# A change to a kernel

A Trainium2 kernel in raw Bass. Each change is traced through the code before it is run; then its result is given, and at the end why.

## The inputs

From the reference program:

~~~python
kernel_name = 'mk_xattn_seq_d1_seqx_r4_fa4a87'
_drawn_inputs = setup_inputs
def setup_inputs(seed: int=0):
    np.random.seed(seed)
    _w = jnp.asarray
    def _rec_inputs():
        import jax
        import jax.numpy as jnp
        _rk = jax.random.key(seed)
        x = -0.000125 + 0.9999 * jax.random.normal(jax.random.fold_in(_rk, 1), (16, 128, 1024), jnp.float32)
        _lenS = 128 - jax.random.randint(jax.random.fold_in(_rk, 7), (16,), 0, max(1, 128 // 4) + 1, jnp.int32)
        _lenS2 = 128 - jax.random.randint(jax.random.fold_in(_rk, 8), (16,), 0, max(1, 128 // 4) + 1, jnp.int32)
        _ctx_4096P = jax.random.normal(jax.random.fold_in(_rk, 11), (16, 16, 1024), jnp.float32)
        _ctx_4096c = jax.random.dirichlet(jax.random.fold_in(_rk, 511), 0.3 * jnp.ones((16,), jnp.float32), (16, 128))
        _ctx_4096t = jnp.einsum('bsk,bkd->bsd', _ctx_4096c, _ctx_4096P)
        _ctx_4096t = _ctx_4096t * jax.lax.rsqrt(jnp.mean(jnp.square(_ctx_4096t)) + 1e-12) * 0.953939
        ctx_4096 = -1.52775e-05 + 0.999936 * (_ctx_4096t + 0.3 * jax.random.normal(jax.random.fold_in(_rk, 611), (16, 128, 1024), jnp.float32))
        return (x, ctx_4096)
    x, ctx_4096 = _rec_inputs()
    def _L0_xattn_setup():
        import jax, jax.numpy as jnp
        import numpy as np
        B, C, N, H = (16, 128, 1024, 8)
        key = jax.random.key(seed)
        ks = jax.random.split(key, 10)
        s = 0.02
        return {'rgb_emb': jax.random.normal(ks[0], (B, C, N), jnp.float32), 'geo_emb': jax.random.normal(ks[1], (B, C, N), jnp.float32), 'wq_rgb': jax.random.normal(ks[2], (C, C), jnp.float32) * s, 'wk_rgb': jax.random.normal(ks[3], (C, C), jnp.float32) * s, 'wv_rgb': jax.random.normal(ks[4], (C, C), jnp.float32) * s, 'wq_point': jax.random.normal(ks[5], (C, C), jnp.float32) * s, 'wk_point': jax.random.normal(ks[6], (C, C), jnp.float32) * s, 'wv_point': jax.random.normal(ks[7], (C, C), jnp.float32) * s, 'proj_r2p': jax.random.normal(ks[8], (C, C), jnp.float32) * s, 'proj_p2r': jax.random.normal(ks[9], (C, C), jnp.float32) * s}
    _L0_xattn_all = _L0_xattn_setup()
    _L0_xattn_in = {k: v for k, v in _L0_xattn_all.items() if k in ('wq_rgb', 'wk_rgb', 'wv_rgb', 'wq_point', 'wk_point', 'wv_point', 'proj_r2p', 'proj_p2r')}
    del _L0_xattn_all
    return {'x': x, 'ctx_4096': ctx_4096, 'L0_xattn_wq_rgb': _L0_xattn_in['wq_rgb'], 'L0_xattn_wk_rgb': _L0_xattn_in['wk_rgb'], 'L0_xattn_wv_rgb': _L0_xattn_in['wv_rgb'], 'L0_xattn_wq_point': _L0_xattn_in['wq_point'], 'L0_xattn_wk_point': _L0_xattn_in['wk_point'], 'L0_xattn_wv_point': _L0_xattn_in['wv_point'], 'L0_xattn_proj_r2p': _L0_xattn_in['proj_r2p'], 'L0_xattn_proj_p2r': _L0_xattn_in['proj_p2r']}
def setup_inputs(seed=0):
    import zlib
    import numpy as np
    out = dict(_drawn_inputs(seed))
    spreads = {}
    factors = {'L0_xattn_wq_rgb': 8.0,
     'L0_xattn_wk_rgb': 8.0,
     'L0_xattn_wv_rgb': 5.733,
     'L0_xattn_wq_point': 8.0,
     'L0_xattn_wk_point': 8.0,
     'L0_xattn_wv_point': 6.041,
     'L0_xattn_proj_r2p': 5.559,
     'L0_xattn_proj_p2r': 5.836}
    for name, (base, spread) in spreads.items():
        noise = np.random.default_rng([zlib.crc32(name.encode()), seed]).standard_normal(out[name].shape)
        drawn = base * np.exp(spread * noise) if base else spread * noise
        out[name] = jnp.asarray(drawn.astype(out[name].dtype))
    for name, factor in factors.items():
        out[name] = (out[name] * factor).astype(out[name].dtype)
    return out
~~~

## The kernel

This version passes the check below. Lines that stand in the diff are not repeated here, as marked.

~~~python
from contextlib import ExitStack
import concourse.bass as bass
from concourse import mybir
F32 = mybir.dt.float32
F32R = mybir.dt.float32r
ALU = mybir.AluOpType
ACT = mybir.ActivationFunctionType
P = 128
HEADS = 8
# ... lines 10 to 21 stand in the diff
    SCALE = float(D) ** -0.5
# ... lines 23 to 29 stand in the diff
        def psum(name, shape):
            return stack.enter_context(nc.psum_tensor(name, shape, F32))
        def sem(name):
            return stack.enter_context(nc.semaphore(name))
        xz = sb("xz", [P, PAIRS, 2, N])
# ... lines 35 to 46 stand in the diff
        uv = sb("uv", [P, 2, P])
        scores = sb("scores", [P, 2, P])
        min_neg = sb("min_neg", [P, 2])
        row_sum = sb("row_sum", [P, 2])
        row_inv = sb("row_inv", [P, 2])
        probs = sb("probs", [P, 2, P])
        y_sb = sb("y_sb", [P, 2, P])
        t_hi = sb("t_hi", [P, 2, P], F32R)
        t_lo = sb("t_lo", [P, 2, P], F32R)
        w_sb = sb("w_sb", [P, 8, P])
        wu_hi = sb("wu_hi", [P, 2, P], F32R)
        wu_lo = sb("wu_lo", [P, 2, P], F32R)
        warm = sb("warm", [P, P], mybir.dt.bfloat16)
# ... lines 60 to 83 stand in the diff
        wu_loaded = sem("wu_loaded")
        warm_ready = sem("warm_ready")
        wu_hi_ready = sem("wu_hi_ready")
# ... lines 87 to 94 stand in the diff
        uv_done = sem("uv_done")
        uv_copied = sem("uv_copied")
        s_done = sem("s_done")
        s_masked = sem("s_masked")
        exp_done = sem("exp_done")
        inv_done = sem("inv_done")
        probs_ready = sem("probs_ready")
        y_done = sem("y_done")
        y_copied = sem("y_copied")
        t_done = sem("t_done")
        t_summed = sem("t_summed")
        t_hi_ready = sem("t_hi_ready")
# ... lines 107 to 123 stand in the diff
            nc.gpsimd.memset(ident2[:, :, :], 0.0).then_inc(ident_ready, 1)
            pool.wait_ge(ident_ready, 1)
            nc.gpsimd.affine_select(out=ident2[:, :, :], in_=ident2[:, :, :], compare_op=ALU.not_equal, fill=1.0,
                                    base=0, pattern=[[0, 2], [-1, P]], channel_multiplier=1).then_inc(ident_ready, 1)
            nc.gpsimd.memset(head_mask[:, :], 0.0).then_inc(mask_ready, 1)
            pool.wait_ge(mask_ready, 1)
            mask = head_mask[:, :].rearrange("p (h d) -> p h d", h=HEADS)
            nc.gpsimd.affine_select(out=mask, in_=mask, compare_op=ALU.is_ge, fill=OFF_HEAD, base=0,
                                    pattern=[[-D, HEADS], [0, D]], channel_multiplier=1).then_inc(mask_ready, 1)
# ... lines 133 to 179 stand in the diff
                sp.dma_start(out[B - 1][:, cols], out_sb[:, (B - 1) % OUT_SLOTS, cols]).then_inc(last_stored[half], 16)
            for s in range(OUT_SLOTS):
                sp.wait_ge(out_stored[s], 16 * len(range(s, B - 1, OUT_SLOTS)))
            for half in range(2):
# ... lines 184 to 195 stand in the diff
                    cols = slice(t * TILE, (t + 1) * TILE)
                    last = nc.tensor.matmul(gram_ps, xt[:, b % 2, cols], gt[:, b % 2, cols], start=(t == 0),
# ... lines 198 to 221 stand in the diff
                    else:
                        pe.wait_ge(uv_copied, s)
# ... lines 224 to 232 stand in the diff
                    else:
                        pe.wait_ge(s_masked, 2 * s)
# ... lines 235 to 387 stand in the diff
    from concourse import mybir as _mybir
    from concourse.bass_utils import run_bass_kernel_spmd as _run
    w = {name[len("L0_xattn_"):]: _np.asarray(a) for name, a in inputs.items() if name.startswith("L0_xattn_")}
    packed = [w["wq_rgb"].T, w["wk_rgb"].T, w["wk_point"].T, w["wq_point"].T, w["proj_p2r"].T, w["proj_r2p"].T,
              w["wv_point"], w["wv_rgb"]]
    arrays = {
        "in_x_dram": _np.ascontiguousarray(inputs["x"]),
        "in_ctx_dram": _np.ascontiguousarray(inputs["ctx_4096"]),
        "in_weights_dram": _np.ascontiguousarray(_np.stack(packed, axis=1)),
    }
    nc = _bacc.Bacc("TRN2", target_bir_lowering=False, num_devices=1)
    args = [nc.dram_tensor(name, a.shape, _mybir.dt.from_np(a.dtype), kind="ExternalInput").ap()
            for name, a in arrays.items()]
    out = nc.dram_tensor("out_0_dram", arrays["in_x_dram"].shape, _mybir.dt.float32, kind="ExternalOutput").ap()
    bass_cross_channel_attention(nc, *args, out)
    r = _run(nc, [arrays], core_ids=[0])
    return r.results[0]["out_0_dram"]
~~~

## The check

Each version is built for the chip and then run in the instruction-level simulator with its race detector on. The run must end, and the outputs must be finite and agree with the reference within bounds. A version can fail by a data race, a semaphore race, a deadlock, NaN or inf, wrong values, a read of memory that it has not written, or a refusal by the build. The simulator fills memory that was never written with NaN and refuses most reads of bytes that still belong to an earlier tile.

## Change 1, to the kernel above

~~~diff
--- before.py
+++ after.py
@@ -10,12 +10,14 @@
 TILE = 128
 BANK = 512
 QUAD = 32
-SLOTS = 4
+RAW_SLOTS = 6
+SPLIT_SLOTS = 3
+OUT_SLOTS = 3
 PAIRS = 2
-OUT_SLOTS = 4
 OFF_HEAD = -3.0e38
 WARM = 56
 WQR, WKR, WKP, WQP, PP, PR, WVP, WVR = range(8)
+VECTOR_PAIRS = ((3, 4), (5, 6), (8, 9), (11, 12), (13, 14))
 def bass_cross_channel_attention(nc: bass.Bass, x, ctx, weights, out):
     B, C, N = x.shape
     D = C // HEADS
@@ -23,7 +25,9 @@
     HALF = N // 2
     TILES = N // TILE
     QUADS = P // QUAD
-    assert C == P and HALF == BANK and B % (2 * PAIRS) == 0 and B >= 2 * SLOTS
+    on_vector = [b for pair in VECTOR_PAIRS for b in pair]
+    on_tensor = [b for b in range(B) if b not in on_vector]
+    assert C == P and HALF == BANK and B == 16 and on_tensor[0] == 0
     with ExitStack() as stack:
         def sb(name, shape, dt=F32):
             return stack.enter_context(nc.sbuf_tensor(name, shape, dt))
@@ -35,12 +39,12 @@
         gz = sb("gz", [P, PAIRS, 2, N])
         xt = sb("xt", [P, 2, N])
         gt = sb("gt", [P, 2, N])
-        x_raw = sb("x_raw", [P, SLOTS, N])
-        g_raw = sb("g_raw", [P, SLOTS, N])
-        x_hi = sb("x_hi", [P, SLOTS, N], F32R)
-        x_lo = sb("x_lo", [P, SLOTS, N], F32R)
-        g_hi = sb("g_hi", [P, SLOTS, N], F32R)
-        g_lo = sb("g_lo", [P, SLOTS, N], F32R)
+        x_raw = sb("x_raw", [P, RAW_SLOTS, N])
+        g_raw = sb("g_raw", [P, RAW_SLOTS, N])
+        x_hi = sb("x_hi", [P, SPLIT_SLOTS, N], F32R)
+        x_lo = sb("x_lo", [P, SPLIT_SLOTS, N], F32R)
+        g_hi = sb("g_hi", [P, SPLIT_SLOTS, N], F32R)
+        g_lo = sb("g_lo", [P, SPLIT_SLOTS, N], F32R)
         out_sb = sb("out_sb", [P, OUT_SLOTS, N])
         gram_hi = sb("gram_hi", [P, P], F32R)
         gram_lo = sb("gram_lo", [P, P], F32R)
@@ -60,24 +64,24 @@
         ident2 = sb("ident2", [P, 2, P])
         head_mask = sb("head_mask", [P, P])
         out_ps = psum("out_ps", [P, N])
+        xt_ps = psum("xt_ps", [P, BANK])
+        gt_ps = psum("gt_ps", [P, BANK])
         gram_bank = psum("gram_bank", [P, BANK])
-        uv_bank = psum("uv_bank", [P, BANK])
-        s_bank = psum("s_bank", [P, BANK])
-        exp_bank = psum("exp_bank", [P, BANK])
-        y_bank = psum("y_bank", [P, BANK])
+        ue_bank = psum("ue_bank", [P, BANK])
+        sy_bank = psum("sy_bank", [P, BANK])
         t_bank = psum("t_bank", [P, BANK])
         gram_ps = gram_bank[:, 0:P]
-        uv_ps = uv_bank[:, 0:2 * P]
-        s_ps = s_bank[:, 0:2 * P]
-        exp_ps = exp_bank[:, 0:2 * P]
-        y_ps = y_bank[:, 0:2 * P]
+        uv_ps = ue_bank[:, 0:2 * P]
+        exp_ps = ue_bank[:, 2 * P:4 * P]
+        s_ps = sy_bank[:, 0:2 * P]
+        y_ps = sy_bank[:, 2 * P:4 * P]
         t_ps = t_bank[:, 0:2 * P]
-        xz_first = sem("xz_first")
-        gz_first = sem("gz_first")
+        x_first = sem("x_first")
+        g_first = sem("g_first")
         xz_loaded = [sem(f"xz_loaded{s}") for s in range(PAIRS)]
         gz_loaded = [sem(f"gz_loaded{s}") for s in range(PAIRS)]
-        x_loaded = [sem(f"x_loaded{s}") for s in range(SLOTS)]
-        g_loaded = [sem(f"g_loaded{s}") for s in range(SLOTS)]
+        x_loaded = [sem(f"x_loaded{s}") for s in range(RAW_SLOTS)]
+        g_loaded = [sem(f"g_loaded{s}") for s in range(RAW_SLOTS)]
         out_stored = [sem(f"out_stored{s}") for s in range(OUT_SLOTS)]
         last_stored = [sem(f"last_stored{half}") for half in range(2)]
         w_loaded = sem("w_loaded")
@@ -87,8 +91,11 @@
         wu_lo_ready = sem("wu_lo_ready")
         ident_ready = sem("ident_ready")
         mask_ready = sem("mask_ready")
+        xt_done = sem("xt_done")
+        gt_done = sem("gt_done")
+        xt_copied = sem("xt_copied")
         xt_turned = sem("xt_turned")
-        gt_turned = sem("gt_turned")
+        gt_ready = sem("gt_ready")
         gram_done = sem("gram_done")
         gram_hi_ready = sem("gram_hi_ready")
         gram_lo_ready = sem("gram_lo_ready")
@@ -107,17 +114,28 @@
         t_lo_ready = sem("t_lo_ready")
         x_hi_ready = sem("x_hi_ready")
         g_hi_ready = sem("g_hi_ready")
-        lo_ready = sem("lo_ready")
+        x_lo_ready = sem("x_lo_ready")
+        g_lo_ready = sem("g_lo_ready")
         half_done = sem("half_done")
         half_copied = sem("half_copied")
         x_turn = x.rearrange("b (a k) (q m) -> q k (b a) m", a=QUADS, q=QUADS)
         g_turn = ctx.rearrange("b (a k) (q m) -> q k (b a) m", a=QUADS, q=QUADS)
-        def load_turned(eng, src, dst, done, first, count, quads):
-            pair, at = first // 2 % PAIRS, first % 2
+        def load_turned(eng, src, dst, loaded, pair, quads):
+            first = VECTOR_PAIRS[pair][0]
             for q in quads:
-                into = dst[q * QUAD:(q + 1) * QUAD, pair, at:at + count, :]
+                into = dst[q * QUAD:(q + 1) * QUAD, pair % PAIRS, :, :]
                 eng.dma_start(into.rearrange("p e (a m) -> p (e a) m", a=QUADS),
-                              src[q][:, QUADS * first:QUADS * (first + count), :]).then_inc(done, 16)
+                              src[q][:, QUADS * first:QUADS * (first + 2), :]).then_inc(loaded[pair % PAIRS], 16)
+        def pair_turned(eng, pair):
+            eng.wait_ge(xt_turned, 4 * pair + 4)
+            eng.wait_ge(gt_ready, 2 * VECTOR_PAIRS[pair][1] + 2)
+        def x_turned_half(eng, b, half):
+            if b in on_vector:
+                eng.wait_ge(xt_turned, 2 * on_vector.index(b) + 1 + half)
+            else:
+                eng.wait_ge(xt_copied, 2 * on_tensor.index(b) + 1 + half)
+        def plain_loaded(eng, b, loaded):
+            eng.wait_ge(loaded[b % RAW_SLOTS], 16 * (b // RAW_SLOTS) + 16)
         block = stack.enter_context(nc.Block())
         @block.gpsimd
         def _(pool):
@@ -133,47 +151,53 @@
             pool.wait_ge(mask_ready, 2)
             nc.gpsimd.affine_select(out=mask, in_=mask, compare_op=ALU.is_ge, fill=OFF_HEAD, base=D - 1,
                                     pattern=[[D, HEADS], [0, D]], channel_multiplier=-1).then_inc(mask_ready, 1)
-            def split_lo(b, raw, hi, lo, hi_ready):
-                slot = b % SLOTS
-                pool.wait_ge(hi_ready, b + 1)
-                if b >= SLOTS:
-                    pool.wait_ge(half_done, 2 * (b - SLOTS) + 2)
-                nc.gpsimd.tensor_tensor(lo[:, slot, :], raw[:, slot, :], hi[:, slot, :].bitcast(F32),
-                                        ALU.subtract).then_inc(lo_ready, 1)
             for b in range(B):
-                split_lo(b, x_raw, x_hi, x_lo, x_hi_ready)
-                split_lo(b, g_raw, g_hi, g_lo, g_hi_ready)
+                raw_slot, slot = b % RAW_SLOTS, b % SPLIT_SLOTS
+                if b >= SPLIT_SLOTS:
+                    pool.wait_ge(half_done, 2 * (b - SPLIT_SLOTS) + 2)
+                pool.wait_ge(x_hi_ready, b + 1)
+                nc.gpsimd.tensor_tensor(x_lo[:, slot, :], x_raw[:, raw_slot, :], x_hi[:, slot, :].bitcast(F32),
+                                        ALU.subtract).then_inc(x_lo_ready, 1)
+                pool.wait_ge(g_hi_ready, b + 1)
+                nc.gpsimd.tensor_tensor(g_lo[:, slot, :], g_raw[:, raw_slot, :], g_hi[:, slot, :].bitcast(F32),
+                                        ALU.subtract).then_inc(g_lo_ready, 1)
         @block.sync
         def _(sp):
             def load_plain(b):
-                slot = b % SLOTS
+                slot = b % RAW_SLOTS
                 sp.dma_start(x_raw[:, slot, :], x[b]).then_inc(x_loaded[slot], 16)
                 sp.dma_start(g_raw[:, slot, :], ctx[b]).then_inc(g_loaded[slot], 16)
             def store(b):
                 sp.wait_ge(half_copied, 2 * b + 2)
                 sp.dma_start(out[b], out_sb[:, b % OUT_SLOTS, :]).then_inc(out_stored[b % OUT_SLOTS], 16)
-            load_turned(sp, x_turn, xz, xz_first, 0, 1, (0, 2, 1, 3))
-            load_turned(sp, g_turn, gz, gz_first, 0, 1, (0, 2, 1, 3))
+            first, second = slice(0, HALF), slice(HALF, N)
+            sp.dma_start(x_raw[:, 0, first], x[0][:, first]).then_inc(x_first, 16)
+            sp.dma_start(g_raw[:, 0, first], ctx[0][:, first]).then_inc(g_first, 16)
+            sp.dma_start(x_raw[:, 0, second], x[0][:, second]).then_inc(x_loaded[0], 16)
+            sp.dma_start(g_raw[:, 0, second], ctx[0][:, second]).then_inc(g_loaded[0], 16)
+            load_plain(1)
             sp.dma_start(w_sb[:, WQR:WKR + 1, :], weights[:, WQR:WKR + 1, :]).then_inc(wu_loaded, 16)
-            load_turned(sp, x_turn, xz, xz_loaded[0], 1, 1, (0, 2, 1, 3))
-            load_turned(sp, g_turn, gz, gz_loaded[0], 1, 1, (0, 2, 1, 3))
-            load_plain(0)
+            load_plain(2)
             sp.dma_start(w_sb[:, WKP:, :], weights[:, WKP:, :]).then_inc(w_loaded, 16)
-            load_turned(sp, x_turn, xz, xz_loaded[1], 2, 2, (0, 2, 1, 3))
-            load_turned(sp, g_turn, gz, gz_loaded[1], 2, 2, (0, 2, 1, 3))
-            for b in range(1, SLOTS):
-                load_plain(b)
-            for i in range(2, B + 4):
-                if i % 2 == 0 and i + 2 < B:
-                    sp.wait_ge(xt_turned, 2 * i)
-                    sp.wait_ge(gt_turned, 2 * i)
-                    load_turned(sp, x_turn, xz, xz_loaded[(i + 2) // 2 % PAIRS], i + 2, 2, (0, 2, 1, 3))
-                    load_turned(sp, g_turn, gz, gz_loaded[(i + 2) // 2 % PAIRS], i + 2, 2, (0, 2, 1, 3))
-                if 0 <= i - 4 < B - 1:
+            load_turned(sp, x_turn, xz, xz_loaded, 0, (0, 1))
+            load_turned(sp, g_turn, gz, gz_loaded, 0, (0, 1))
+            load_plain(3)
+            load_turned(sp, x_turn, xz, xz_loaded, 1, (0, 1))
+            load_turned(sp, g_turn, gz, gz_loaded, 1, (0, 1))
+            load_plain(4)
+            load_plain(5)
+            for i in range(3, B + 3):
+                for pair in range(PAIRS, len(VECTOR_PAIRS)):
+                    if i == VECTOR_PAIRS[pair - PAIRS][1] + 1:
+                        pair_turned(sp, pair - PAIRS)
+                        load_turned(sp, x_turn, xz, xz_loaded, pair, (0, 1))
+                        load_turned(sp, g_turn, gz, gz_loaded, pair, (0, 1))
+                if i + 3 < B:
+                    sp.wait_ge(x_lo_ready, i - 2)
+                    sp.wait_ge(g_lo_ready, i - 2)
+                    load_plain(i + 3)
+                if i >= 4:
                     store(i - 4)
-                if i >= 3 and i + 1 < B:
-                    sp.wait_ge(lo_ready, 2 * (i - 3) + 2)
-                    load_plain(i + 1)
             for half in range(2):
                 sp.wait_ge(half_copied, 2 * B - 1 + half)
                 cols = slice(half * HALF, (half + 1) * HALF)
@@ -184,12 +208,27 @@
                 sp.wait_ge(last_stored[half], 16)
         @block.tensor
         def _(pe):
-            pe.wait_ge(warm_ready, 1)
-            for _ in range(WARM):
-                nc.tensor.matmul(out_ps[:, 0:P], warm[:, :], warm[:, :], start=True, stop=True)
+            def turn(b, half, raw, first_loaded, loaded, ps, done):
+                if b == 0 and half == 0:
+                    pe.wait_ge(first_loaded, 16)
+                else:
+                    plain_loaded(pe, b, loaded)
+                for t in range(TILES // 2):
+                    cols = slice(half * HALF + t * TILE, half * HALF + (t + 1) * TILE)
+                    last = nc.tensor.transpose(ps[:, t * TILE:(t + 1) * TILE], raw[:, b % RAW_SLOTS, cols],
+                                               ident2[:, 0, :])
+                last.then_inc(done, 1)
+            def turn_half(b, half):
+                n = on_tensor.index(b)
+                if n or half:
+                    pe.wait_ge(xt_copied, 2 * n + half)
+                turn(b, half, x_raw, x_first, x_loaded, xt_ps, xt_done)
+                if n or half:
+                    pe.wait_ge(gt_ready, 2 * b + 1 if half else 2 * on_tensor[n - 1] + 2)
+                turn(b, half, g_raw, g_first, g_loaded, gt_ps, gt_done)
             def gram_half(b, half):
-                pe.wait_ge(xt_turned, 2 * b + 1 + half)
-                pe.wait_ge(gt_turned, 2 * b + 1 + half)
+                x_turned_half(pe, b, half)
+                pe.wait_ge(gt_ready, 2 * b + 1 + half)
                 if half == 0 and b >= 1:
                     pe.wait_ge(gram_lo_ready, b)
                 for t in range(half * TILES // 2, (half + 1) * TILES // 2):
@@ -198,24 +237,33 @@
                                             stop=(t == TILES - 1))
                 if half == 1:
                     last.then_inc(gram_done, 1)
-            def last_parts(b, half, first, end):
-                slot = b % SLOTS
+            def last_half(b, half):
+                slot = b % SPLIT_SLOTS
                 cols = slice(half * HALF, (half + 1) * HALF)
-                parts = [(t_hi, 0, x_hi), (t_hi, 0, x_lo), (t_hi, 1, g_hi), (t_hi, 1, g_lo), (t_lo, 0, x_hi), (t_lo, 1, g_hi)]
-                if first == 0 and b >= 1:
+                parts = [(t_hi, 0, x_hi), (t_hi, 1, g_hi), (t_hi, 0, x_lo), (t_hi, 1, g_lo), (t_lo, 0, x_hi), (t_lo, 1, g_hi)]
+                if half == 0:
+                    pe.wait_ge(t_hi_ready, b + 1)
+                if b >= 1:
                     pe.wait_ge(half_copied, 2 * (b - 1) + 1 + half)
-                for n in range(first, end):
-                    w, which, moving = parts[n]
+                for n, (w, which, moving) in enumerate(parts):
+                    if half == 0 and n == 2:
+                        pe.wait_ge(x_lo_ready, b + 1)
+                        pe.wait_ge(g_lo_ready, b + 1)
                     if half == 0 and n == 4:
                         pe.wait_ge(t_lo_ready, b + 1)
                     last = nc.tensor.matmul(out_ps[:, cols], w[:, which, :], moving[:, slot, cols], start=(n == 0),
                                             stop=(n == len(parts) - 1))
-                if end == len(parts):
-                    last.then_inc(half_done, 1)
-            for i in range(1, B + 3):
-                g, s, l = i - 1, i - 2, i - 3
-                gram_on, small_on, last_on = g < B, 0 <= s < B, 0 <= l < B
-                if small_on:
+                last.then_inc(half_done, 1)
+            pe.wait_ge(warm_ready, 1)
+            for _ in range(WARM):
+                nc.tensor.matmul(out_ps[:, 0:P], warm[:, :], warm[:, :], start=True, stop=True)
+            pe.wait_ge(ident_ready, 2)
+            for i in range(B + 4):
+                g, s, y, l = i - 1, i - 2, i - 3, i - 4
+                if l >= 0:
+                    last_half(l, 0)
+                    last_half(l, 1)
+                if 0 <= s < B:
                     pe.wait_ge(gram_lo_ready, s + 1)
                     if s == 0:
                         pe.wait_ge(wu_lo_ready, 1)
@@ -224,9 +272,30 @@
                     nc.tensor.matmul(uv_ps, gram_hi[:, :], wu_hi[:, :, :], start=True, stop=False)
                     nc.tensor.matmul(uv_ps, gram_hi[:, :], wu_lo[:, :, :], start=False, stop=False)
                     nc.tensor.matmul(uv_ps, gram_lo[:, :], wu_hi[:, :, :], start=False, stop=True).then_inc(uv_done, 1)
-                if gram_on:
+                if i in on_tensor:
+                    turn_half(i, 0)
+                if 0 <= y < B:
+                    if y >= 1:
+                        pe.wait_ge(y_copied, y)
+                    pe.wait_ge(probs_ready, y + 1)
+                    for a, wv in enumerate((WVP, WVR)):
+                        last = nc.tensor.matmul(y_ps[:, a * P:(a + 1) * P], probs[:, a, :], w_sb[:, wv, :],
+                                                start=True, stop=True)
+                    last.then_inc(y_done, 1)
+                if 0 <= g < B:
                     gram_half(g, 0)
-                if small_on:
+                if 0 <= y < B:
+                    pe.wait_ge(y_copied, y + 1)
+                    if y >= 1:
+                        pe.wait_ge(t_lo_ready, y)
+                    nc.tensor.matmul(t_ps[:, 0:P], y_sb[:, 1, :], w_sb[:, PR, :], start=True, stop=True)
+                    nc.tensor.matmul(t_ps[:, P:2 * P], y_sb[:, 0, :], w_sb[:, PP, :], start=True,
+                                     stop=True).then_inc(t_done, 1)
+                if i in on_tensor:
+                    turn_half(i, 1)
+                if 0 <= g < B:
+                    gram_half(g, 1)
+                if 0 <= s < B:
                     pe.wait_ge(uv_copied, s + 1)
                     if s == 0:
                         pe.wait_ge(w_loaded, 16)
@@ -235,153 +304,149 @@
                     nc.tensor.matmul(s_ps[:, 0:P], uv[:, 0, :], w_sb[:, WKP, :], start=True, stop=True)
                     nc.tensor.matmul(s_ps[:, P:2 * P], w_sb[:, WQP, :], uv[:, 1, :], start=True,
                                      stop=True).then_inc(s_done, 1)
-                if last_on:
-                    pe.wait_ge(t_hi_ready, l + 1)
-                    pe.wait_ge(lo_ready, 2 * l + 2)
-                    last_parts(l, 0, 0, 6)
-                if gram_on:
-                    gram_half(g, 1)
-                if last_on:
-                    last_parts(l, 1, 0, 2)
-                if small_on:
-                    if s >= 1:
-                        pe.wait_ge(y_copied, s)
-                    pe.wait_ge(probs_ready, s + 1)
-                    for a, wv in enumerate((WVP, WVR)):
-                        last = nc.tensor.matmul(y_ps[:, a * P:(a + 1) * P], probs[:, a, :], w_sb[:, wv, :],
-                                                start=True, stop=True)
-                    last.then_inc(y_done, 1)
-                if last_on:
-                    last_parts(l, 1, 2, 6)
-                if small_on:
-                    pe.wait_ge(y_copied, s + 1)
-                    if s >= 1:
-                        pe.wait_ge(t_lo_ready, s)
-                    nc.tensor.matmul(t_ps[:, 0:P], y_sb[:, 1, :], w_sb[:, PR, :], start=True, stop=True)
-                    nc.tensor.matmul(t_ps[:, P:2 * P], y_sb[:, 0, :], w_sb[:, PP, :], start=True,
-                                     stop=True).then_inc(t_done, 1)
         @block.scalar
         def _(act):
             def split_hi(b, raw, loaded, hi, hi_ready):
-                slot = b % SLOTS
-                act.wait_ge(loaded[slot], 16 * (b // SLOTS) + 16)
-                if b >= SLOTS:
-                    act.wait_ge(half_done, 2 * (b - SLOTS) + 2)
-                nc.scalar.copy(hi[:, slot, :], raw[:, slot, :]).then_inc(hi_ready, 1)
+                plain_loaded(act, b, loaded)
+                if b == 0:
+                    act.wait_ge(x_first, 16)
+                    act.wait_ge(g_first, 16)
+                if b >= SPLIT_SLOTS:
+                    act.wait_ge(half_done, 2 * (b - SPLIT_SLOTS) + 2)
+                nc.scalar.copy(hi[:, b % SPLIT_SLOTS, :], raw[:, b % RAW_SLOTS, :]).then_inc(hi_ready, 1)
             def evacuate(b, half):
                 act.wait_ge(half_done, 2 * b + 1 + half)
                 if half == 0 and b >= OUT_SLOTS:
                     act.wait_ge(out_stored[b % OUT_SLOTS], 16 * (b // OUT_SLOTS))
                 cols = slice(half * HALF, (half + 1) * HALF)
                 nc.scalar.copy(out_sb[:, b % OUT_SLOTS, cols], out_ps[:, cols]).then_inc(half_copied, 1)
-            act.wait_ge(wu_loaded, 16)
-            nc.scalar.copy(wu_hi[:, :, :], w_sb[:, WQR:WKR + 1, :]).then_inc(wu_hi_ready, 1)
-            for i in range(1, B + 4):
-                g, s, l, e = i - 1, i - 2, i - 3, i - 4
-                gram_on, small_on, last_on, out_on = g < B, 0 <= s < B, 0 <= l < B, 0 <= e < B
-                if out_on:
-                    evacuate(e, 1)
-                if small_on:
+            def copy_xt(b, half):
+                act.wait_ge(xt_done, 2 * on_tensor.index(b) + 1 + half)
+                if b >= 2:
+                    act.wait_ge(gram_done, b - 1)
+                nc.scalar.copy(xt[:, b % 2, half * HALF:(half + 1) * HALF], xt_ps[:, :]).then_inc(xt_copied, 1)
+            for i in range(B + 4):
+                s, y, l = i - 2, i - 3, i - 4
+                for pair in range(len(VECTOR_PAIRS)):
+                    if i == (1 + pair if pair < PAIRS else VECTOR_PAIRS[pair - PAIRS][1] + 1):
+                        if pair >= PAIRS:
+                            pair_turned(act, pair - PAIRS)
+                        load_turned(act, x_turn, xz, xz_loaded, pair, (2, 3))
+                if 0 <= s < B:
+                    act.wait_ge(gram_done, s + 1)
+                    if s >= 1:
+                        act.wait_ge(uv_done, s)
+                    nc.scalar.copy(gram_hi[:, :], gram_ps).then_inc(gram_hi_ready, 1)
+                if 0 <= y < B:
+                    if y >= 1:
+                        act.wait_ge(probs_ready, y)
+                    for a in range(2):
+                        act.wait_ge(s_masked, 2 * y + 1 + a)
+                        nc.scalar.activation(exp_ps[:, a * P:(a + 1) * P], scores[:, a, :], ACT.Exp,
+                                             bias=min_neg[:, a:a + 1], scale=-1.0,
+                                             accum_out=row_sum[:, a:a + 1]).then_inc(exp_done, 1)
+                if 0 <= s < B:
+                    split_hi(s, x_raw, x_loaded, x_hi, x_hi_ready)
+                if l >= 0:
+                    evacuate(l, 0)
+                for pair in range(len(VECTOR_PAIRS)):
+                    if i == (1 + pair if pair < PAIRS else VECTOR_PAIRS[pair - PAIRS][1] + 1):
+                        load_turned(act, g_turn, gz, gz_loaded, pair, (2, 3))
+                if l >= 0:
+                    evacuate(l, 1)
+                if 0 <= s < B:
                     act.wait_ge(uv_done, s + 1)
                     if s >= 1:
                         act.wait_ge(s_done, s)
                     nc.scalar.copy(uv[:, :, :], uv_ps.rearrange("p (a c) -> p a c", a=2)).then_inc(uv_copied, 1)
-                if last_on:
-                    act.wait_ge(t_summed, l + 1)
-                    if l >= 1:
-                        act.wait_ge(half_done, 2 * l)
+                if i in on_tensor:
+                    copy_xt(i, 0)
+                if i == 0:
+                    act.wait_ge(wu_loaded, 16)
+                    nc.scalar.copy(wu_hi[:, :, :], w_sb[:, WQR:WKR + 1, :]).then_inc(wu_hi_ready, 1)
+                if 0 <= s < B:
+                    split_hi(s, g_raw, g_loaded, g_hi, g_hi_ready)
+                if 0 <= y < B:
+                    act.wait_ge(t_summed, y + 1)
+                    if y >= 1:
+                        act.wait_ge(half_done, 2 * y)
                     nc.scalar.copy(t_hi[:, :, :], t_ps.rearrange("p (a c) -> p a c", a=2)).then_inc(t_hi_ready, 1)
-                if gram_on:
-                    split_hi(g, x_raw, x_loaded, x_hi, x_hi_ready)
-                if small_on:
-                    if s >= 1:
-                        act.wait_ge(probs_ready, s)
-                    for a in range(2):
-                        act.wait_ge(s_masked, 2 * s + 1 + a)
-                        nc.scalar.activation(exp_ps[:, a * P:(a + 1) * P], scores[:, a, :], ACT.Exp,
-                                             bias=min_neg[:, a:a + 1], scale=-1.0,
-                                             accum_out=row_sum[:, a:a + 1]).then_inc(exp_done, 1)
-                if last_on:
-                    evacuate(l, 0)
-                if gram_on:
-                    act.wait_ge(gram_done, g + 1)
-                    if g >= 1:
-                        act.wait_ge(uv_done, g)
-                    nc.scalar.copy(gram_hi[:, :], gram_ps).then_inc(gram_hi_ready, 1)
-                    split_hi(g, g_raw, g_loaded, g_hi, g_hi_ready)
+                if i in on_tensor:
+                    copy_xt(i, 1)
         @block.vector
         def _(dve):
-            def turn_half(b, half, src, first_loaded, loaded, dst, turned):
-                pair = b // 2 % PAIRS
-                if b == 0:
-                    dve.wait_ge(first_loaded, 64)
-                elif b == 1:
-                    dve.wait_ge(loaded[0], 64)
-                else:
-                    dve.wait_ge(loaded[pair], 64 * (b // 2 // PAIRS) + 64)
-                if b >= 2:
-                    dve.wait_ge(gram_done, b - 1)
-                blocks = src[:, pair, b % 2, :].rearrange("p (a j i) -> p j a i", a=QUADS, i=QUAD)
+            def turn_half(b, half, src, loaded, dst, turned):
+                n = on_vector.index(b)
+                pair, at = n // 2, n % 2
+                dve.wait_ge(loaded[pair % PAIRS], 64 * (pair // PAIRS) + 64)
+                dve.wait_ge(gram_done, b - 1)
+                blocks = src[:, pair % PAIRS, at, :].rearrange("p (a j i) -> p j a i", a=QUADS, i=QUAD)
                 first = half * TILES // 2
                 cols = slice(half * HALF, (half + 1) * HALF)
                 nc.vector.transpose(dst[:, b % 2, cols].rearrange("p (j a k) -> p j a k", a=QUADS, k=QUAD),
                                     blocks[:, first:first + TILES // 2, :, :]).then_inc(turned, 1)
+            def copy_gt(b, half):
+                dve.wait_ge(gt_done, 2 * on_tensor.index(b) + 1 + half)
+                if b >= 2:
+                    dve.wait_ge(gram_done, b - 1)
+                nc.vector.tensor_copy(gt[:, b % 2, half * HALF:(half + 1) * HALF], gt_ps[:, :]).then_inc(gt_ready, 1)
             nc.vector.memset(warm[:, :], 0.0).then_inc(warm_ready, 1)
+            dve.wait_ge(ident_ready, 2)
+            dve.wait_ge(mask_ready, 3)
+            t_both = t_ps.rearrange("p (a c) -> p a c", a=2)
             for i in range(B + 3):
-                g, s, l = i - 1, i - 2, i - 3
-                turn_on, gram_on, small_on, last_on = i < B, 0 <= g < B, 0 <= s < B, 0 <= l < B
-                if last_on:
-                    if l == 0:
-                        dve.wait_ge(ident_ready, 2)
-                    dve.wait_ge(t_done, l + 1)
-                    t_both = t_ps.rearrange("p (a c) -> p a c", a=2)
-                    nc.vector.tensor_tensor(t_both, t_both, ident2[:, :, :], ALU.add).then_inc(t_summed, 1)
-                if turn_on:
-                    turn_half(i, 0, xz, xz_first, xz_loaded, xt, xt_turned)
-                if last_on:
-                    dve.wait_ge(t_hi_ready, l + 1)
-                    if l >= 1:
-                        dve.wait_ge(half_done, 2 * l)
-                    nc.vector.tensor_tensor(t_lo[:, :, :], t_both, t_hi[:, :, :].bitcast(F32),
-                                            ALU.subtract).then_inc(t_lo_ready, 1)
-                if turn_on:
-                    turn_half(i, 0, gz, gz_first, gz_loaded, gt, gt_turned)
+                g, y = i - 2, i - 3
+                small_on = 0 <= y < B
                 if small_on:
-                    if s == 0:
-                        dve.wait_ge(mask_ready, 3)
-                    dve.wait_ge(s_done, s + 1)
+                    dve.wait_ge(s_done, y + 1)
                     for a in range(2):
                         nc.vector.tensor_tensor_reduce(out=scores[:, a, :], in0=s_ps[:, a * P:(a + 1) * P],
                                                        in1=head_mask[:, :], scale=-SCALE, scalar=3.0e38, op0=ALU.add,
                                                        op1=ALU.min, accum_out=min_neg[:, a:a + 1]).then_inc(s_masked, 1)
-                if turn_on:
-                    turn_half(i, 1, xz, xz_first, xz_loaded, xt, xt_turned)
+                if 0 <= g < B:
+                    dve.wait_ge(gram_hi_ready, g + 1)
+                    if g >= 1:
+                        dve.wait_ge(uv_done, g)
+                    nc.vector.tensor_tensor(gram_lo[:, :], gram_ps, gram_hi[:, :].bitcast(F32),
+                                            ALU.subtract).then_inc(gram_lo_ready, 1)
+                if i in on_vector:
+                    turn_half(i, 0, xz, xz_loaded, xt, xt_turned)
+                if small_on:
+                    dve.wait_ge(exp_done, 2 * y + 2)
+                    nc.vector.reciprocal(row_inv[:, :], row_sum[:, :]).then_inc(inv_done, 1)
+                    dve.wait_ge(inv_done, y + 1)
+                    if y >= 1:
+                        dve.wait_ge(y_done, y)
+                    nc.vector.tensor_tensor(probs[:, :, :], exp_ps.rearrange("p (a c) -> p a c", a=2),
+                                            row_inv[:, :].unsqueeze(2).to_broadcast([P, 2, P]),
+                                            ALU.mult).then_inc(probs_ready, 1)
+                if i in on_vector:
+                    turn_half(i, 0, gz, gz_loaded, gt, gt_ready)
+                    turn_half(i, 1, xz, xz_loaded, xt, xt_turned)
+                if small_on:
+                    dve.wait_ge(y_done, y + 1)
+                    if y >= 1:
+                        dve.wait_ge(t_done, y)
+                    nc.vector.tensor_copy(y_sb[:, :, :], y_ps.rearrange("p (a c) -> p a c", a=2)).then_inc(y_copied, 1)
+                if i in on_vector:
+                    turn_half(i, 1, gz, gz_loaded, gt, gt_ready)
+                if i in on_tensor:
+                    copy_gt(i, 0)
                 if i == 0:
                     dve.wait_ge(wu_hi_ready, 1)
                     nc.vector.tensor_tensor(wu_lo[:, :, :], w_sb[:, WQR:WKR + 1, :], wu_hi[:, :, :].bitcast(F32),
                                             ALU.subtract).then_inc(wu_lo_ready, 1)
                 if small_on:
-                    dve.wait_ge(exp_done, 2 * s + 2)
-                    nc.vector.reciprocal(row_inv[:, :], row_sum[:, :]).then_inc(inv_done, 1)
-                    dve.wait_ge(inv_done, s + 1)
-                    if s >= 1:
-                        dve.wait_ge(y_done, s)
-                    nc.vector.tensor_tensor(probs[:, :, :], exp_ps.rearrange("p (a c) -> p a c", a=2),
-                                            row_inv[:, :].unsqueeze(2).to_broadcast([P, 2, P]),
-                                            ALU.mult).then_inc(probs_ready, 1)
-                if gram_on:
-                    dve.wait_ge(gram_hi_ready, g + 1)
-                    if g >= 1:
-                        dve.wait_ge(uv_done, g)
-                    nc.vector.tensor_tensor(gram_lo[:, :], gram_ps, gram_hi[:, :].bitcast(F32),
-                                            ALU.subtract).then_inc(gram_lo_ready, 1)
+                    dve.wait_ge(t_done, y + 1)
+                    nc.vector.tensor_tensor(t_both, t_both, ident2[:, :, :], ALU.add).then_inc(t_summed, 1)
+                if i in on_tensor:
+                    copy_gt(i, 1)
                 if small_on:
-                    dve.wait_ge(y_done, s + 1)
-                    if s >= 1:
-                        dve.wait_ge(t_done, s)
-                    nc.vector.tensor_copy(y_sb[:, :, :], y_ps.rearrange("p (a c) -> p a c", a=2)).then_inc(y_copied, 1)
-                if turn_on:
-                    turn_half(i, 1, gz, gz_first, gz_loaded, gt, gt_turned)
+                    dve.wait_ge(t_hi_ready, y + 1)
+                    if y >= 1:
+                        dve.wait_ge(half_done, 2 * y)
+                    nc.vector.tensor_tensor(t_lo[:, :, :], t_both, t_hi[:, :, :].bitcast(F32),
+                                            ALU.subtract).then_inc(t_lo_ready, 1)
 def kernel(**inputs):
     import numpy as _np
     import concourse.bacc as _bacc
~~~

### Trace

1. Hunks in order.
- Constants: RAW_SLOTS 6, SPLIT_SLOTS 3, OUT_SLOTS 3, VECTOR_PAIRS; on_tensor = 0, 1, 2, 7, 10, 15.
- SBUF: x_raw and g_raw get 6 slots, the four hi/lo buffers 3, out_sb 3.
- PSUM: new xt_ps and gt_ps. uv_ps and exp_ps share ue_bank; s_ps and y_ps share sy_bank.
- Semaphores: x_first, g_first, xt_done, gt_done, xt_copied, gt_ready, x_lo_ready, g_lo_ready.
- Helpers load_turned, pair_turned, x_turned_half, plain_loaded.
- Pool: the lo split is inlined.
- SP: new load order; turned loads cover quads (0, 1).
- PE: fp32 transposes, last_half, loop reordered with s = i-2, y = i-3, l = i-4.
- ACT: copy_xt, DMAs for quads (2, 3), loop reordered.
- DVE: copy_gt, loop reordered.

2. Space. Slots of 4 KiB per partition: xz and gz 8, xt and gt 4, raw 12, hi/lo 12, out_sb 3; 39 slots, 156 KiB. The version before had 8+4+8+16+4 = 40, so SBUF shrinks. PSUM: out_ps 2 banks plus xt_ps, gt_ps, gram_bank, ue_bank, sy_bank, t_bank makes 8 of 8. It fits.

3. New operands. `nc.tensor.transpose(ps[...], raw[...], ident2[:, 0, :])` is fp32 from SBUF into fp32 PSUM, 128 columns inside one bank. ident2 is written by Pool and PE has `pe.wait_ge(ident_ready, 2)`. copy_xt is on ACT and copy_gt on DVE, each with one PSUM input. Both engines may read PSUM.

4. First loads. x_raw slot 0 arrives in two halves, on x_first and x_loaded[0]. `turn` waits first_loaded for b = 0, half 0, and plain_loaded (16) for half 1. split_hi(0) waits both. For b = 6, plain_loaded waits 32 on slot 0: 16 from batch 0's second half and 16 from load_plain(6). The counts agree.

5. Raw slot reuse. load_plain(i+3) overwrites batch i-3 after `x_lo_ready >= i-2`, Pool's read of batch i-3. Pool waited x_hi_ready, so ACT's read is done. Is PE's transpose of raw done? For b = 1, split_hi(1) is at ACT trip 3, after copy_xt(1, 1) at trip 1 waited xt_done. For g: gram_hi of s = 1 at trip 3 waits gram_done 2, which follows gt_ready and gt_done. Closed.

6. Turned loads. Each pair gets 2 DMAs from SP and 2 from ACT: 64 on loaded[pair % 2], matching `64 * (pair // PAIRS) + 64`. Pair 2 reloads slot 0 at i = 5 after xt_turned 4 and gt_ready 10, the last DVE transposes of batch 4. gt_ready rises twice per batch in batch order on DVE, so 2b+1+half holds. Pair 4 loads at i = 10 after xt_turned 12 and gt_ready 20 (batch 9). ACT's second load of gz follows its own earlier pair_turned in the same trip.

7. xt_ps and gt_ps reuse. For b = 7, n = 3, half 0 waits xt_copied 6 and gt_ready 2·2+2 = 6, the copies of batch 2. Half 1 waits xt_copied 7 and gt_ready 15, the half-0 copies of batch 7. Writes to xt[:, b % 2] wait gram_done b-1, the gram of batch b-2. Ordered.

8. ue_bank. It is touched by PE (uv matmuls for s = i-2), ACT (exp writes for y = i-3, uv copy) and DVE (probs read of exp_ps). The Trainium skill, page "PSUM — Partial Sum Buffer", states that two engines on one bank and quadrant at once collide, even at disjoint columns and even read against read. All these accesses span 128 partitions.

Trip i = 3, s = 1, y = 0. PE's uv matmuls wait `gram_lo_ready >= 2` and `uv_copied >= 1`; l = -1, so no last_half precedes them. DVE at trip 3 issues the two reduces (s_masked 1, 2), then gram_lo for g = 1 (gram_lo_ready 2). ACT at trip 3 copies gram_hi for s = 1, waits s_masked 1, and writes exp_ps[:, 0:128], then s_masked 2 and exp_ps[:, 128:256].

Does anything order the exp writes against the uv matmuls? ACT waits `uv_done >= s` = 1 before gram_hi, which is batch 0's matmuls only; `uv_done >= s+1` = 2 comes later, after the exps. PE waits on neither exp_done nor probs_ready before uv; probs_ready y+1 is waited only afterwards. Both sides come after the gram_hi copy: ACT's next instructions are the two exps, held only by s_masked 1 and 2, while DVE computes gram_lo and PE starts three matmuls into the same bank. A PE write and an ACT write on ue_bank are unordered at trip 3, and they are close in time.

9. ue_bank, further pairs. DVE's probs read of exp_ps at trip 3 waits exp_done 2, inv_done 1; its `uv_done >= g` wait is for 1. PE's uv(1) matmuls are unordered against it as well. ACT's uv copy at trip 3 waits uv_done 2 and s_done 1, not probs_ready 1, so an ACT read and a DVE read of the bank are unordered too. Middle trip i = 9 (s = 7, y = 6): uv waits gram_lo_ready 8 and uv_copied 7, with last_half(5) ahead; its waits (t_hi_ready 6, half_copied 9 and 10, x_lo_ready 6, g_lo_ready 6, t_lo_ready 6) come from trip 8 or earlier, before exp(6) in ACT's order. Still no edge. Last case i = 17 (s = 15, y = 14) is alike.

10. sy_bank. Trip i: DVE reduces read s_ps(y), PE writes y_ps(y) after probs_ready y+1, which follows the reduces through exp_done. DVE reads y_ps after y_done. PE writes s_ps(s) at the end of the trip, after the t matmuls waited y_copied y+1 and with `s_masked >= 2s`. The next reduces wait s_done. This bank is fully chained. All matmuls there are single with start=True, so clearing bits harms nothing.

11. Deadlock? Trip 0: PE turn_half(0, 1) needs xt_copied 1 (ACT, first step) and gt_ready 1 (DVE, after mask_ready 3). ACT's wu_hi copy precedes copy_xt(0, 1) and needs only a DMA. Trip 4: ACT evacuate(0, 0) needs half_done 1, whose needs (t_hi, t_lo, lo splits of batch 0) come from trips 2 and 3. split_hi(s) waits half_done 2(s-3)+2, from PE trip i-1. evacuate(b) waits store(b-3), issued at SP trip b+1 behind x_lo_ready b-1, which ACT trip b enables. ACT's t_hi waits half_done 2y, from last_half(y-1) at the head of the same PE trip. No cycle appears.

12. Stores. range(3, 19) stores batches 0 to 14; batch 15 goes by halves from slot 0, after out_stored[0] reaches 80 = 16·5 (batches 0, 3, 6, 9, 12). The final waits use len(range(s, 15, 3)) = 5. Consistent.

13. Weighing. Space, operands, counts and progress hold, and sy_bank is ordered. The fault is ue_bank: uv_ps and exp_ps had separate banks before, and no printed wait orders PE's uv matmuls against ACT's exp writes or DVE's probs read. The columns are disjoint, so the values alone would not expose it; it shows as a bank conflict. The missing order is present on every schedule, first at trip 3. The forecast is a data race on ue_bank.

Verdict before the run: it fails with a data race (chance of passing: 12 in 100).

### Result

The version failed with a data race.

~~~text
PsumBankConflict: PSUM bank conflict (core 0): PE WRITE(ue_bank) and the earlier Activation WRITE(ue_bank) both use PSUM bank 5, partitions 0-31, and nothing orders them: the earlier instruction is Activation instruction #22 and engine PE is only synchronized with Activation instructions through #20.
Prior Instruction I-1275 : ACT Activation wait:S[s_masked]>=2 out=[dt.float32@ue_bank_set+384:[[512, 128], [1, 128]], dt.float32@row_sum_set+1:[[2, 128], [1, 1]]] in=[dt.float32@scores_set+128:[[256, 128], [1, 128]], dt.float32@min_neg_set+1:[[2, 128], [1, 1]], -1, 0] func=ActivationFunctionType.Exp  update:S[exp_done]++1
Current Instruction I-432 :  PE Matmult wait:S[uv_copied]>=1 out=[dt.float32@ue_bank_set:[[512, 128], [1, 256]]] in=[dt.float32r@wu_hi_set:[[256, 128], [1, 256]], dt.float32r@gram_hi_set:[[128, 128], [1, 128]]] start_tensor_calc=True stop_tensor_calc=False tile_size=(128, 128) tile_position=(0, 0) 
~~~

## Trying a fix

Step 8 found it: PE's `uv_ps` matmul I-432 meets Activation's Exp write I-1275 on `ue_bank`, with #22 beyond the synchronized #20. Step 9's pairs share the cause. SBUF can hold the exponentials, which removes every such pair without reordering the loops or needing a ninth bank.

~~~diff
--- before.py
+++ after.py
@@ -73,5 +73,5 @@
         gram_ps = gram_bank[:, 0:P]
         uv_ps = ue_bank[:, 0:2 * P]
-        exp_ps = ue_bank[:, 2 * P:4 * P]
+        exp_ps = sb("exp_sb", [P, 2 * P])[:, :]
         s_ps = sy_bank[:, 0:2 * P]
         y_ps = sy_bank[:, 2 * P:4 * P]
~~~

Only the uv matmuls and their Activation copy still use `ue_bank`, and `uv_done` and `uv_copied` order those. The SBUF exponentials stay guarded by `exp_done` and `probs_ready`. The tensor adds 1 KiB per partition to 156 KiB of large buffers plus the small tensors, which should fit. The main remaining risk is a second fault in the reordered loops that the first one hid; the other banks trace as ordered. Chance of passing: 87 in 100.

The patched version passed the check.

The pass confirms, for the build and the simulator, that the SBUF exponentials fit and that no second fault showed; the patched version was not run on a chip. The patch cures the fault and adds no wait. It gives up the packing of `exp_ps` beside `uv_ps` and takes 1 KiB of SBUF per partition. By the code, moving PE's `probs_ready` wait ahead of the uv matmuls would also order them (not run), but the uv matmuls could then no longer overlap the exps.

## Why change 1 failed

The deciding rule is in the Trainium skill, "PSUM — Partial Sum Buffer": two engines must be ordered per bank and quadrant, whatever the columns. Before the change, `exp_bank` and `uv_bank` were separate, so the two streams needed no order between them. A chip could be harmed too (not run): an overlap raises status 1004 and a colliding ScalarE write is mostly dropped.

The trace in hindsight. Step 8 decided it and holds: it names the trip, the two engines and the waits that the message bears out.

Step 13 is false for the chip in "the values alone would not expose it": the PSUM page has a colliding ScalarE write mostly dropped, so where the two overlap the exp values would be wrong.

The further pairs in step 9, DVE's `probs` read against the uv matmuls and the uv copy, are unordered in the code but were not reported. The patched version lacks them, since `exp_ps` now lies in SBUF. Its pass bears out steps 3, 10 and 11 for the build and the simulator only.

To carry over. When a change folds two PSUM regions into one bank, list every engine that touches either region and find a semaphore chain for each pair of accesses by different engines that share a 32-partition quadrant, across pipeline stages too; disjoint columns do not separate them.
